# A change to a kernel

A Trainium2 kernel in raw Bass. Each change is traced through the code before it is run; then its result is given, and at the end why.

## The inputs

From the reference program:

~~~python
kernel_name = 'mk_decoder_postln_d4_seqx_r8_7c8a6e'
~~~

The reference program's inputs, by name, type and shape:

~~~text
x: float32 [32, 128, 128]
ctx_512: float32 [32, 77, 64]
L0_attn_Wq: float32 [128, 128]
L0_attn_Wk: float32 [128, 128]
L0_attn_Wv: float32 [128, 128]
L0_attn_Wo: float32 [128, 128]
L0_xattn_Wq: float32 [128, 128]
L0_xattn_bq: float32 [128]
L0_xattn_Wk: float32 [64, 128]
L0_xattn_bk: float32 [128]
L0_xattn_Wv: float32 [64, 128]
L0_xattn_bv: float32 [128]
L0_ffn_Wfc_s: float32 [128, 512]
L0_ffn_bfc_s: float32 [512]
L0_ffn_Wproj_s: float32 [512, 128]
L0_ffn_bproj_s: float32 [128]
L0_ffn_Wr: float32 [128, 8]
L0_ffn_Wfc: float32 [8, 128, 512]
L0_ffn_bfc: float32 [8, 512]
L0_ffn_Wproj: float32 [8, 512, 128]
L0_ffn_bproj: float32 [8, 128]
L1_attn_Wq: float32 [4, 128, 128]
L1_attn_Wk: float32 [4, 128, 128]
L1_attn_Wv: float32 [4, 128, 128]
L1_attn_Wo: float32 [4, 128, 128]
L1_attn_bo: float32 [4, 128]
L1_attn_ln1_g: float32 [4, 128]
L1_attn_ln1_b: float32 [4, 128]
L1_attn_W1: float32 [4, 128, 512]
L1_attn_b1: float32 [4, 512]
L1_attn_W2: float32 [4, 512, 128]
L1_attn_b2: float32 [4, 128]
L1_attn_ln2_g: float32 [4, 128]
L1_attn_ln2_b: float32 [4, 128]
L1_xattn_Wq: float32 [128, 128]
L1_xattn_Wkv: float32 [256, 64]
L1_xattn_Wo: float32 [128, 128]
L1_ffn_gate_w: float32 [8, 128]
L1_ffn_gate_b: float32 [8]
L1_ffn_w0: float32 [8, 256, 128]
L1_ffn_b0: float32 [8, 256]
L1_ffn_w1: float32 [8, 256, 128]
L1_ffn_b1: float32 [8, 256]
L1_ffn_w2: float32 [8, 128, 256]
L1_ffn_b2: float32 [8, 128]
L2_attn_Wq: float32 [128, 128]
L2_attn_bq: float32 [128]
L2_attn_Wk: float32 [128, 128]
L2_attn_bk: float32 [128]
L2_attn_Wv: float32 [128, 128]
L2_attn_bv: float32 [128]
L2_attn_Wo: float32 [128, 128]
L2_attn_bo: float32 [128]
L2_xattn_ln1_g: float32 [128]
L2_xattn_ln1_b: float32 [128]
L2_xattn_ln2_g: float32 [128]
L2_xattn_ln2_b: float32 [128]
L2_xattn_a1_wq: float32 [16, 128, 32]
L2_xattn_a1_wk: float32 [16, 128, 32]
L2_xattn_a1_wv: float32 [16, 128, 32]
L2_xattn_a1_li1_w: float32 [512, 128]
L2_xattn_a1_li1_b: float32 [128]
L2_xattn_a1_lnx_g: float32 [128]
L2_xattn_a1_lnx_b: float32 [128]
L2_xattn_a1_lny_g: float32 [128]
L2_xattn_a1_lny_b: float32 [128]
L2_xattn_a1_ln3_g: float32 [128]
L2_xattn_a1_ln3_b: float32 [128]
L2_xattn_a1_li2_w: float32 [128, 512]
L2_xattn_a1_li2_b: float32 [512]
L2_xattn_a1_li3_w: float32 [512, 128]
L2_xattn_a1_li3_b: float32 [128]
L2_xattn_a2_wq: float32 [16, 128, 32]
L2_xattn_a2_wk: float32 [16, 64, 32]
L2_xattn_a2_wv: float32 [16, 64, 32]
L2_xattn_a2_li1_w: float32 [512, 128]
L2_xattn_a2_li1_b: float32 [128]
L2_xattn_a2_lnx_g: float32 [128]
L2_xattn_a2_lnx_b: float32 [128]
L2_xattn_a2_lny_g: float32 [64]
L2_xattn_a2_lny_b: float32 [64]
L2_xattn_a2_ln3_g: float32 [128]
L2_xattn_a2_ln3_b: float32 [128]
L2_xattn_a2_li2_w: float32 [128, 512]
L2_xattn_a2_li2_b: float32 [512]
L2_xattn_a2_li3_w: float32 [512, 128]
L2_xattn_a2_li3_b: float32 [128]
L2_ffn_weight: float32 [128, 128]
L3_attn_W_q: float32 [128, 128]
L3_attn_b_q: float32 [128]
L3_attn_W_k: float32 [128, 128]
L3_attn_b_k: float32 [128]
L3_attn_W_v: float32 [128, 128]
L3_attn_b_v: float32 [128]
L3_attn_W_o: float32 [128, 128]
L3_attn_b_o: float32 [128]
L3_attn_rel_k_table: float32 [5, 8]
L3_attn_rel_v_table: float32 [5, 8]
L3_xattn_Wq: float32 [128, 128]
L3_xattn_bq: float32 [128]
L3_xattn_Wk: float32 [64, 128]
L3_xattn_bk: float32 [128]
L3_xattn_Wv: float32 [64, 128]
L3_xattn_bv: float32 [128]
L3_ffn_Wq: float32 [128, 128]
L3_ffn_Wk: float32 [128, 128]
L3_ffn_Wv: float32 [128, 128]
L3_ffn_Wo: float32 [128, 128]
L3_ffn_bo: float32 [128]
L3_ffn_Wr: float32 [128, 8]
L3_ffn_We1: float32 [8, 128, 512]
L3_ffn_be1: float32 [8, 512]
L3_ffn_We2: float32 [8, 512, 128]
L3_ffn_be2: float32 [8, 128]
L3_ffn_ln1_g: float32 [128]
L3_ffn_ln1_b: float32 [128]
L3_ffn_ln2_g: float32 [128]
L3_ffn_ln2_b: float32 [128]
~~~

## The kernel

This version passes the check below. Parts that the changes do not touch are left out, as marked.

~~~python
from contextlib import ExitStack
import concourse.bass as bass
from concourse import mybir
F32 = mybir.dt.float32
BF16 = mybir.dt.bfloat16
I32 = mybir.dt.int32
U32 = mybir.dt.uint32
ALU = mybir.AluOpType
ACT = mybir.ActivationFunctionType
AX_X = mybir.AxisListType.X
P = 128
BATCH = 32
CTX_LEN, CTX_DIM = 77, 64
CHAINS = 2
PER = 4
GROUP = CHAINS * PER
GROUPS = BATCH // GROUP
TOK = PER * P
CTOK = PER * CTX_LEN
HEADS = 16
EXPERTS = 8
# ... lines 22 to 24 left out
FRONT_ROWS, BACK_ROWS = (0, 1), (2, 3)
POOL_SUMS = (0, 1)
DEPTH = 4
SLOTS = 4
TOKENS = BATCH * P
ROW_BLOCK = 256
TILES = ROW_BLOCK // P
MOST = TOKENS // ROW_BLOCK
BLOCKS = 2 * TOKENS // ROW_BLOCK + EXPERTS - 1
ROWS = EXPERTS * TOKENS + TOKENS
ZEROING = 36
ROW = P + 1
PAIRS = 2 * TOKENS
OUT_COLS = 128 + 512
# ... lines 39 to 95 left out
        out.append(dict(name=tagged(name, g), group=g, entries=entries, column=at[name], width=columns(entries)[1],
                        freed=freed, block=None, outs=OUTS.get(name)))
# ... lines 98 to 123 left out
def tagged(name, g):
    return f"{name}#{g}"
# ... lines 126 to 128 left out
def sequence(part, g):
# ... lines 130 to 132 left out
        seq.append(dict(kind="norm", name=name, src=src, after=after, dst=dst, eps=1e-5, g=None, add=None, behind=None,
                        centred=False) | k)
        return ("normed", name)
    def mha(name, src, after, res, dst, **k):
        seq.append(dict(kind="mha", name=name, src=src, after=after, res=res, dst=dst, D=8, nk=P, mask=None,
                        rope=False, rel=False, kv=None, kv_after=None, bias=False, bo=None, post=False,
                        linear=False, wipes=False, wiped=None) | k)
        return ("residual", name)
    def xattn(name, after):
        seq.append(dict(kind="xattn", name=name, src=X, after=after))
        return ("residual", name)
    def mlp(name, src, after, res, dst, adds, **k):
        seq.append(dict(kind="mlp", name=name, src=src, after=after, res=res, dst=dst, adds=adds) | k)
        return ("residual", name)
    def route(name, base, src, after, **k):
        seq.append(dict(kind="route", name=name, base=base, src=src, after=after, glu=False) | k)
    def combine(name, src):
        seq.append(dict(kind="combine", name=name, src=src))
        return ("residual", name)
    if part in ("mixed 0", "mixed 1"):
# ... lines 153 to 183 left out
        seq.append(dict(kind="linear", name="L2_ffn", src=X, after=e))
# ... lines 185 to 197 left out
    for st in seq:
# ... lines 199 to 202 left out
        for k in ("after", "kv_after"):
            if st.get(k):
                st[k] = (st[k][0], tagged(st[k][1], g))
    return seq
MIXTURES = [dict(kind="experts", name="L0_ffn", part=0, route="L0_route", combine="L0_combine", shared=True,
                 act=ACT.Gelu_apprx_tanh, glu=False),
            dict(kind="experts", name="L1_ffn", part=1, route="L1_route", combine="L1_combine", shared=False,
# ... lines 210 to 226 stand in the diff
    return out
LANES = 2 * CHAINS
FLOWS = (0, 1, 2,)
PART_OF = {"L0_attn": 0, "L1_xattn": 1, "L2_attn": 2, "L2_a1": 2, "L2_a2": 2, "L3_attn": 2, "L3_ffn": 2}
def routing_steps(route, at, pairs):
# ... lines 232 to 242 left out
STEPS = {
# ... lines 244 to 256 left out
                (13, "squares", "L3_attn_ln"), (14, "variance", "L3_attn_ln")] + crossed_steps("L3_xattn", 16),
    "L3_ffn": HEAD + [(2, "keep", None), (13, "squares", "L3_ffn_ln1"), (14, "variance", "L3_ffn_ln1")]
    + routing_steps("L3_route", 15, 8),
}
def flow_visits(flow):
    if flow < 2:
        return [(("L0_attn", "L1_xattn")[flow], g, c) for g in range(GROUPS) for c in range(CHAINS)]
# ... lines 264 to 270 stand in the diff
    def __init__(self, flow):
        self.flow = flow
        self.visits = [(stage_of(name, g, "mha"), c) for name, g, c in flow_visits(flow)]
        last = max(slot for name, _, _ in flow_visits(flow)[-1:] for slot, _, _ in STEPS[name])
        self.ticks = range(-4, PER * (len(self.visits) - 1) + last // 2 + 1)
# ... lines 276 to 282 left out
        for v, (st, c) in enumerate(self.visits):
# ... lines 284 to 299 left out
def segments(seq):
    out, combine, norms, prev = [], None, [], None
    for st in seq:
# ... lines 303 to 311 left out
        out.append(dict(combine=combine, norms=norms, stage=st, prev=prev))
# ... lines 313 to 315 left out
        combine, norms, prev = None, [], st
    out.append(dict(combine=combine, norms=norms, stage=None, prev=prev))
    return out
def step(front):
    next(front, None)
def drain(front):
    for _ in front:
        pass
# ... lines 324 to 349 left out
    def made(self, label, key, by=1):
        self.counts[label] = self.counts.get(label, 0) + by
        assert (label, key) not in self.seen, (label, key)
        self.seen[(label, key)] = self.counts[label]
        return self.sem(label), by
    def have(self, label, key):
        assert not self.known or (label, key) in self.known, (label, key)
        return self.sem(label), self.known.get((label, key), 1)
# ... lines 358 to 363 left out
        before = self.tenant.get(i)
# ... lines 365 to 367 left out
    def where(self, tile):
        return self.place[tile]
def decoder(nc, io, known):
# ... lines 371 to 380 left out
    C = range(CHAINS)
    S = range(PER)
    groups_chains = [(g, c) for g in range(GROUPS) for c in C]
    items = [(c, s) for c in C for s in S]
    with ExitStack() as ctx:
# ... lines 386 to 388 left out
        banks = Banks(psum, {"flow": range(8), "scores": (0, 1, 2, 3), "turned": (4, 5), "attend": (6,), "wide": (7,),
                             "head": (4, 5), "first": (0, 1, 2), "second": (3, 4, 5),
                             "round": (0, 1, 2, 3, 6, 7), "sums": (4,), "rows": (5,),
                             "item_scores": (0, 1), "item_turned": (2,), "item_out": (3,), "layer": (4, 5, 6, 7)})
        small = sb("small", [P, small_cols])
        slots = [sb(f"slot{i}", [P, slot_cols]) for i in range(SLOTS)]
        def W(name, rows=P):
            name, g = untagged(name)
            if name in small_at:
                o, n = small_at[name]
                return small[0:rows, o:o + n]
            slot, o, n = big_at[name, g]
            return slots[slot][0:rows, o:o + n]
# ... lines 402 to 404 left out
        ident = sb("ident", [P, P])
        identb = sb("identb", [P, P], BF16)
        center = sb("center", [P, P])
        average = sb("average", [P, P])
# ... lines 409 to 412 left out
        eps = {1e-5: sb("eps5", [P, 1]), 1e-6: sb("eps6", [P, 1])}
# ... lines 414 to 422 left out
        B = {}
# ... lines 424 to 435 left out
        qd = [sb(f"qd{c}", [P, 4 * TOK]) for c in C]
# ... lines 437 to 444 left out
        work = sb("work", [P, 2, max(2048, 4 * TOK)])
        probs = [work[:, i, 0:2048].rearrange("p (r j t) -> p r j t", r=4, j=4) for i in range(2)]
        probsT = [sb(f"probsT{i}", [P, 4, 4, P]) for i in range(2)]
# ... lines 448 to 466 left out
        ALL = GROUPS * CHAINS
        chosen = sb("chosen", [P, ALL, 2, PER, EXPERTS], BF16)
        rank = sb("rank", [P, ALL, 2, PER])
        share = sb("share", [P, ALL, 2, PER])
# ... lines 471 to 482 left out
        before = sb("before", [P, P], BF16)
        onesb = sb("onesb", [P, P], BF16)
        back = [sb(f"back{c}", [P, 2, PER, P]) for c in C]
# ... lines 486 to 499 left out
        inner = [t[:].rearrange("p i s d -> p (i s d)")[:, TOK:2 * TOK] for t in back]
        outer = [t[:].rearrange("p i s d -> p (i s d)")[:, 0:TOK] for t in back]
        hidden = [inner[0], inner[1], B["k"][0][:], B["k"][1][:]]
        cross_probs = [B["sq"][c][:, 0:CTOK].rearrange("p (s k) -> p s k", s=PER) for c in C]
        cross_keys = {"L0_xattn": [qd[c][:, 2 * TOK:2 * TOK + CTOK] for c in C],
                      "L3_xattn": [B["k"][c][:, 0:CTOK] for c in C]}
# ... lines 506 to 511 stand in the diff
        w_small = ctx.enter_context(nc.semaphore("w_small"))
        cleared = ctx.enter_context(nc.semaphore("cleared"))
# ... lines 514 to 517 left out
        with nc.Block() as block:
            @block.sync
            def _(sp):
                sp.dma_start(small[:], io["w_small"]).then_inc(w_small, 16)
            @block.gpsimd
            def _(pool):
# ... lines 524 to 531 left out
                keep(ident, ALU.not_equal, 1.0, 0, -1, 1).then_inc(shaped, 1)
                keep(identb, ALU.not_equal, 1.0, 0, -1, 1).then_inc(shaped, 1)
                for name, back in (("causal", 0), ("far", -2)):
                    keep(mask[name], ALU.is_ge, MASKED, back, -1, 1).then_inc(shaped, 1)
                keep(after_mask, ALU.is_ge, 0.0, -1, -1, 1).then_inc(shaped, 1)
                keep(before, ALU.is_ge, 0.0, -1, 1, -1).then_inc(shaped, 1)
# ... lines 538 to 550 left out
                def link(ins):
                    step[0] += 1
                    ins.then_inc(setup_step, 1)
                    dve.wait_ge(setup_step, step[0])
# ... lines 555 to 612 left out
        made, have = ev.made, ev.have
        def input_of(after, c):
            label, name = after
            if label.endswith("_loaded"):
                g = untagged(name)[1]
                label = f"{label}{c}_{g % 2 if label[0] == 'c' else g}"
            return have(label, (name, c))
        def cols(ap, s):
            return ap[:, s * P:(s + 1) * P]
# ... lines 622 to 673 left out
        with nc.Block() as block:
            @block.tensor
            def _(pe):
# ... lines 677 to 681 left out
                def bank(tile, freed_by, kind="flow"):
                    b, before = banks.take(kind, tile, freed_by)
                    if before is not None:
                        pe.wait_ge(*have(*before))
                    return b
# ... lines 687 to 701 left out
                def centre(st, c, ring, i):
                    n, rows, w = st["name"], st.get("rows", P), st.get("cols", TOK)
                    if st["centred"]:
                        return
                    b = bank(("centred", n, c), ("normed", (n, c)), ring)
                    fill(b, waiting(c, i))
                    pe.wait_ge(*input_of(st["after"], c))
                    nc.tensor.matmul(b[0:rows, 0:w], (center if rows == P else center64)[:],
                                     B[st["src"]][c][0:rows, 0:w],
                                     start=True, stop=True).then_inc(*made("centred", (n, c)))
                def variance(st, c, ring, i):
                    n, rows, w = st["name"], st.get("rows", P), st.get("cols", TOK)
                    b = bank(("variance", n, c), ("log_var", (n, c)), ring)
                    if st["centred"]:
                        fill(b, waiting(c, i) + 1)
                    if untagged(n)[0] == "L2_ffn_ln" and c:
                        fill(b, 3)
                    pe.wait_ge(*have("squared", (n, c)))
                    nc.tensor.matmul(b[0:rows, 0:w], average[0:rows, 0:rows],
                                     B["sq"][c][0:rows, 0:w],
                                     start=True, stop=True).then_inc(*made("variance", (n, c)))
# ... lines 723 to 1345 left out
                        nc.tensor.matmul(b[:, 0:TOK], average[:], B["sq"][c][:], start=True, stop=True
                                         ).then_inc(*made("variance", (name, c)))
# ... lines 1348 to 1354 left out
                            nc.tensor.matmul(b[0:64, 0:TOK], layer_weight(i, g, "W" + a), B["hn"][c][:], start=True, stop=True
                                             ).then_inc(*made(a + "_raw", (n, c)))
# ... lines 1357 to 1360 left out
                            ins = nc.tensor.matmul(cols(b, s), cols(B["hn"][c], s), layer_weight(i, g, "Wlin"), start=True,
                                                   stop=True)
# ... lines 1363 to 1367 left out
                            ins = nc.tensor.matmul(cols(b, s), cols(B["hn"][c], s), layer_weight(i, g, "Wv"), start=True,
                                                   stop=True)
# ... lines 1370 to 1436 left out
                def flow(stage, second, then):
# ... lines 1438 to 1646 left out
                    def centre(norm, st, c):
                        norm = stage_of(norm, st["group"], "norm")
                        n, (rows, w) = norm["name"], extent(norm)
                        b = bank(("centred", n, c), ("centre_taken", (n, c)), "round")
                        pe.wait_ge(*input_of(norm["after"], c))
                        nc.tensor.matmul(b[0:rows, 0:w], (center if rows == P else center64)[:],
                                         spot(norm["src"], st["group"], c)[0:rows, 0:w], start=True, stop=True
                                         ).then_inc(*made("centred", (n, c)))
                    def variance(norm, st, c):
                        norm = stage_of(norm, st["group"], "norm")
                        n, (rows, w) = norm["name"], extent(norm)
                        b = bank(("variance", n, c), ("log_var", (n, c)), "round")
                        pe.wait_ge(*have("squared", (n, c)))
                        nc.tensor.matmul(b[0:rows, 0:w], average[0:rows, 0:rows], B["sq"][c][0:rows, 0:w],
                                         start=True, stop=True).then_inc(*made("variance", (n, c)))
# ... lines 1662 to 1739 left out
                    work = dict(keys=keys, queries=queries, values=values, diagonals=diagonals, out=output, centre=centre,
                                variance=variance, up=up, down=down, linear=ternary, x_keys=x_keys, x_queries=x_queries,
# ... lines 1742 to 1746 left out
                    for t in flow.ticks:
# ... lines 1748 to 1773 left out
                            warm(6, "round")
# ... lines 1775 to 1780 stand in the diff
                        combine(seg["combine"], c)
                        yield
                    for i, st in enumerate(seg["norms"]):
                        centred_in, variance_in = norm_rings(seg, c, i)
                        centre(st, c, centred_in, i)
                        yield
                        variance(st, c, variance_in, i)
                        yield
                    if not seg["norms"] and not seg["combine"]:
                        yield
# ... lines 1791 to 1797 stand in the diff
                    second = front(seg, 1)
                    crossing(seg, first, second)
                    if after is None:
                        drain(second)
                        break
                    first = front(after, 0)
# ... lines 1804 to 1810 left out
            def _(act):
# ... lines 1812 to 1817 left out
                def square(st, c):
                    n, rows, w = st["name"], st.get("rows", P), st.get("cols", TOK)
                    act.wait_ge(*(input_of(st["after"], c) if st["centred"] else have("centred", (n, c))))
                    src = B[st["src"]][c] if st["centred"] else banks.where(("centred", n, c))
                    nc.scalar.activation(B["sq"][c][0:rows, 0:w], src[0:rows, 0:w],
                                         ACT.Square).then_inc(*made("squared", (n, c)))
                def inverse_deviation(st, c):
                    n, rows, w = st["name"], st.get("rows", P), st.get("cols", TOK)
                    rs = B["rs"][c][0:rows, 0:w]
                    if st["behind"]:
                        act.wait_ge(*have("normed", (st["behind"], c)))
                    act.wait_ge(*have("variance", (n, c)))
                    nc.scalar.activation(rs, banks.where(("variance", n, c))[0:rows, 0:w], ACT.Ln,
                                         bias=eps[st["eps"]][0:rows], scale=float(P // rows)).then_inc(*made("log_var", (n, c)))
# ... lines 1832 to 2012 left out
                    def squares(src, after, name, c):
                        act.wait_ge(*have(*after))
                        nc.scalar.activation(B["sq"][c][:], src, ACT.Square).then_inc(*made("squared", (name, c)))
                    applied = {c: tagged("L0_ffn_ln", GROUPS - 1) for c in C}
                    def deviation(name, c):
                        act.wait_ge(*have("normed", (applied[c], c)))
                        applied[c] = name
                        act.wait_ge(*have("variance", (name, c)))
                        nc.scalar.activation(B["rs"][c][:], banks.where(("variance", name, c))[:, 0:TOK], ACT.Ln,
                                             bias=eps[1e-5][:]).then_inc(*made("log_var", (name, c)))
                        act.wait_ge(*have("log_var", (name, c)))
                        nc.scalar.activation(B["rs"][c][:], B["rs"][c][:], ACT.Exp, scale=-0.5
                                             ).then_inc(*made("rstd", (name, c)))
# ... lines 2026 to 2206 left out
                def flow(stage, second, then):
# ... lines 2208 to 2321 left out
                    def centre(norm, st, c):
                        norm = stage_of(norm, st["group"], "norm")
                        n, (rows, w) = norm["name"], extent(norm)
                        raw = banks.where(("centred", n, c))[0:rows, 0:w]
                        act.wait_ge(*have("centred", (n, c)))
                        nc.scalar.activation(B["sq"][c][0:rows, 0:w], raw, ACT.Square).then_inc(*made("squared", (n, c)))
                        nc.scalar.activation(spot(norm["dst"], st["group"], c)[0:rows, 0:w], raw, ACT.Copy
                                             ).then_inc(*made("centre_taken", (n, c)))
                    def squares(norm, st, c):
                        norm = stage_of(norm, st["group"], "norm")
                        n = norm["name"]
                        act.wait_ge(*input_of(norm["after"], c))
                        nc.scalar.activation(B["sq"][c][:], spot(norm["src"], st["group"], c), ACT.Square
                                             ).then_inc(*made("squared", (n, c)))
# ... lines 2336 to 2381 left out
                    def keep(_, st, c):
                        g = st["group"]
                        act.wait_ge(*input_of(("normed", tagged("L3_xattn_ln", g)), c))
                        act.dma_start(io["kept"][:, (g * CHAINS + c) * TOK:(g * CHAINS + c + 1) * TOK], B[st["src"]][c][:]
                                      ).then_inc(*made(f"kept{c}", (g, c), 16))
                    work = dict(keys=keys, values=values, centre=centre, squares=squares, variance=deviation, up=gelus,
# ... lines 2388 to 2392 left out
                    for t in flow.ticks:
# ... lines 2394 to 2409 left out
                        if prev and not keyed(prev[0]):
                            untangle(t - 1, *prev, FRONT_ROWS + BACK_ROWS)
# ... lines 2412 to 2417 stand in the diff
                        yield
                    for st in seg["norms"]:
# ... lines 2420 to 2423 left out
                    if not seg["norms"] and not seg["combine"]:
                        yield
# ... lines 2426 to 2432 stand in the diff
                    second = front(seg, 1)
                    crossing(seg, first, second)
                    if after is None:
                        drain(second)
                        break
                    first = front(after, 0)
# ... lines 2439 to 2445 left out
            def _(dve):
                linked = [0]
                def link(ins):
                    linked[0] += 1
                    ins.then_inc(*made("vector_step", linked[0]))
                    dve.wait_ge(*have("vector_step", linked[0]))
                V = nc.vector
                def apply(st, c):
                    n, rows, w = st["name"], st.get("rows", P), st.get("cols", TOK)
                    cen = (B[st["src"]][c] if st["centred"] else banks.where(("centred", n, c)))[0:rows, 0:w]
                    rs = B["rs"][c][0:rows, 0:w]
                    dst = B[st["dst"]][c][0:rows, 0:w]
                    dve.wait_ge(*have("rstd", (n, c)))
                    if untagged(n)[0] == "L3_ffn_ln1":
                        dve.wait_ge(*have(f"kept{c}", (st["group"], c)))
                    if st["g"] is None:
                        V.tensor_tensor(dst, cen, rs, ALU.mult).then_inc(*made("normed", (n, c)))
# ... lines 2463 to 2468 left out
                        V.tensor_scalar(dst, rs, gain, shift, ALU.mult, ALU.add).then_inc(*made("normed", (n, c)))
# ... lines 2470 to 2473 left out
                        V.scalar_tensor_tensor(dst, dst, shift, B[st["add"]][c][:], ALU.add,
                                               ALU.add).then_inc(*made("normed", (n, c)))
                    else:
                        V.tensor_scalar(dst, dst, shift, None, ALU.add).then_inc(*made("normed", (n, c)))
# ... lines 2478 to 2540 left out
                        V.tensor_scalar(B["hn"][c][:], raw, rel_col[:, 4:5], None, ALU.add)
                        V.tensor_scalar(B["hn2"][c][:], raw, rel_col[:, 5:6], None, ALU.add).then_inc(*made("vT", (n, c)))
# ... lines 2543 to 2603 left out
                    def add_residual(c):
                        b = banks.where(("proj", n, c))[:, 0:TOK]
                        dve.wait_ge(*have("proj", (n, c)))
                        if st["bo"]:
                            bo = out_bias[untagged(n)[0]][:] if untagged(n)[0] in out_bias else W(st["bo"])
                            V.scalar_tensor_tensor(B[st["dst"]][c][:], b, bo, B[st["res"]][c][:], ALU.add,
                                                   ALU.add).then_inc(*made("residual", (n, c)))
                        else:
                            V.tensor_tensor(B[st["dst"]][c][:], b, B[st["res"]][c][:], ALU.add
                                            ).then_inc(*made("residual", (n, c)))
# ... lines 2614 to 2762 left out
                    def add_residual(c):
                        b = banks.where(("proj", n, c))[:, 0:TOK]
                        dve.wait_ge(*have("proj", (n, c)))
                        if st["bo"]:
                            bo = out_bias[untagged(n)[0]][:] if untagged(n)[0] in out_bias else W(st["bo"])
                            V.scalar_tensor_tensor(B[st["dst"]][c][:], b, bo, B[st["res"]][c][:], ALU.add,
                                                   ALU.add).then_inc(*made("residual", (n, c)))
                        else:
                            V.tensor_tensor(B[st["dst"]][c][:], b, B[st["res"]][c][:], ALU.add
                                            ).then_inc(*made("residual", (n, c)))
# ... lines 2773 to 2882 left out
                    def apply_norm(name, src, dst, c, gain=None):
                        dve.wait_ge(*have("rstd", (name, c)))
                        if gain is None:
                            V.tensor_tensor(dst, src, B["rs"][c][:], ALU.mult).then_inc(*made("normed", (name, c)))
                            return
                        link(V.scalar_tensor_tensor(dst, src, W(gain + "_g"), B["rs"][c][:], ALU.mult, ALU.mult))
                        V.tensor_scalar(dst, dst, W(gain + "_b"), None, ALU.add).then_inc(*made("normed", (name, c)))
# ... lines 2890 to 2892 left out
                        V.scalar_tensor_tensor(stream_of[g, c], banks.where(("proj", n, c))[:, 0:TOK], W(f"L1_{i}_bo"),
                                               layer_input(g, c, i), ALU.add, ALU.add).then_inc(*made("residual", (n, c)))
# ... lines 2895 to 2904 left out
                        V.tensor_tensor(B[f"x{g}"][c][:], y, B[f"x{g}"][c][:], ALU.add).then_inc(*made("residual", (n, c)))
# ... lines 2906 to 3157 left out
                def experts(st, second, then):
# ... lines 3159 to 3170 left out
                    else:
                        list_blocks(st)
                        if st["part"] not in FLOWS:
                            last = next(x for x in seq if x["name"] == tagged(st["route"], GROUPS - 1))
                            for c in C:
                                drain(divide(last, c))
# ... lines 3177 to 3190 left out
                    def rows(k):
                        dve.wait_ge(*have("expert", (n, k)))
                        if k >= 2:
                            dve.wait_ge(*have(f"placed{k % 2}", (n, k - 2, TILES - 1)))
                        dve.wait_ge(*have("place", (n, k)))
                        V.tensor_tensor(dest[:, k % 2], place[k % 3], held[:, 1, k], ALU.add).then_inc(*made("dest", (n, k)))
                        V.tensor_tensor(yrow[k % 2], banks.where(("expert", n, k))[:, 0:ROW_BLOCK].rearrange("p (s d) -> p s d", s=TILES),
                                        E(st, k, "b2").unsqueeze(1).to_broadcast([P, TILES, P]), ALU.add
                                        ).then_inc(*made("rows", (n, k)))
                    take(0)
# ... lines 3201 to 3206 stand in the diff
                            rows(k - 1)
                    step(then)
                    step(then)
                def combine(st, c):
                    n, g = st["name"], st["group"]
                    q = g * CHAINS + c
                    dve.wait_ge(*have(f"gathered{c}", (n, c)))
# ... lines 3214 to 3219 left out
                    ins.then_inc(*made("mixed", (n, c)))
                    dve.wait_ge(*have("proj", (n, c)))
                    V.tensor_tensor(B["u"][c][:], banks.where(("proj", n, c))[:, 0:TOK], B[st["src"]][c][:], ALU.add
                                    ).then_inc(*made("residual", (n, c)))
                def linear(st, second, then):
                    for c in C:
# ... lines 3226 to 3228 left out
                        V.tensor_tensor(B["u"][c][:], banks.where(("proj", st["name"], c))[:, 0:TOK], B[st["src"]][c][:], ALU.add
                                        ).then_inc(*made("residual", (st["name"], c)))
                def flow(stage, second, then):
# ... lines 3232 to 3239 left out
                    def row_max(t, st, c, s, rows):
                        n, nk = st["name"], st["nk"]
                        m = rowmax[t % 2]
                        if rows == FRONT_ROWS and item(t - 2) and not keyed(item(t - 2)[0]):
                            before, b, i = item(t - 2)
# ... lines 3245 to 3324 left out
                            ins = V.tensor_tensor(cols(B[HEADS_OUT[st["part"]]][c], s), t1, by[:, 0, :], ALU.mult)
# ... lines 3326 to 3399 left out
                    def add_residual(_, st, c):
                        n, g = st["name"], st["group"]
                        b = banks.where(("proj", n, c))[:, 0:TOK]
                        dve.wait_ge(*have("proj", (n, c)))
                        if st["bo"]:
                            bo = out_bias[untagged(n)[0]][:] if untagged(n)[0] in out_bias else W(st["bo"])
                            V.scalar_tensor_tensor(B[st["dst"]][c][:], b, bo, spot(st["res"], g, c), ALU.add,
                                                   ALU.add).then_inc(*made("residual", (n, c)))
                        else:
                            V.tensor_tensor(B[st["dst"]][c][:], b, spot(st["res"], g, c), ALU.add
                                            ).then_inc(*made("residual", (n, c)))
# ... lines 3411 to 3493 left out
                    work = dict(keys=keys, queries=queries, values=near_values, diagonals=diagonals, out=add_residual,
                                variance=apply_norm, down=add_mlp, linear=ternary, x_keys=x_keys, x_queries=x_queries,
# ... lines 3496 to 3501 left out
                    for t in flow.ticks:
                        now, prev, past, before = item(t), item(t - 1), item(t - 2), item(t - 3)
# ... lines 3504 to 3522 left out
                        others(2 * t + 1)
                        if flow.flow == 0 and t in (4, 5, 12, 13):
# ... lines 3525 to 3530 stand in the diff
                        combine(seg["combine"], c)
                        yield
                    for st in seg["norms"]:
# ... lines 3534 to 3536 left out
                    if not seg["norms"] and not seg["combine"]:
                        yield
# ... lines 3539 to 3545 stand in the diff
                    crossing(seg, first, second)
                    if after is None:
                        drain(second)
                        break
                    first = front(after, 0)
# ... lines 3551 to 3557 left out
            def _(pool):
                linked, summed = [0], []
                def link(ins):
                    linked[0] += 1
                    ins.then_inc(*made("pool_step", linked[0]))
                    pool.wait_ge(*have("pool_step", linked[0]))
                def kept_late(flow, t, st, c, s):
                    n, nk = st["name"], st["nk"]
                    for r in BACK_ROWS:
                        pool.wait_ge(*have("probsT", (n, c, s, r)))
                        before, b, i = flow.item(t - 2)
                        pool.wait_ge(*have("attended", (before["name"], b, i)))
# ... lines 3570 to 3668 left out
            def _(sp):
# ... lines 3670 to 3682 left out
                def load_weights(i, p):
# ... lines 3684 to 3688 left out
                    if p["block"]:
                        name, k = p["block"]
                        row = sp.value_load(table[0:1, 0, k:k + 1], min_val=0, max_val=(EXPERTS - 1) * P)
# ... lines 3692 to 3703 left out
                def load_outs(i):
                    if i >= 2:
                        sp.wait_ge(*have(f"outs_kept{i % 2}", i - 2))
# ... lines 3707 to 3712 left out
                def keep_outs(i):
                    sp.wait_ge(*have("outs_centred", i))
                    sp.dma_start(io["w_outs"][:, i * OUT_COLS:(i + 1) * OUT_COLS], outs[i % 2]
                                 ).then_inc(*made(f"outs_kept{i % 2}", i, 16))
                def load_rows(name, k):
                    row = sp.value_load(table[0:1, 1, k:k + 1], min_val=0, max_val=ROWS - ROW_BLOCK)
                    if k >= 2:
                        sp.wait_ge(*have("xturn_raw", (name, k - 2)))
                    if k >= 2:
# ... lines 3722 to 3745 stand in the diff
                    n = ROWS // ZEROING
                    sp.dma_start(io["expert_rows"][i * n:(i + 1) * n, :].rearrange("(p r) d -> p (r d)", p=P),
                                 slots[SLOTS - 1][:, 0:n // P * ROW]).then_inc(*made("rows_zeroed", i, 16))
                load_context(1)
                for g in range(1, GROUPS):
# ... lines 3751 to 3756 left out
                load_outs(3)
                keep_outs(2)
# ... lines 3759 to 3766 stand in the diff
                        sp.wait_ge(*have("listed", st["name"]))
                        last = tagged(st["route"], GROUPS - 1)
                    if p["name"] == tagged("L1_0", 0):
                        for h in range(2):
                            sp.wait_ge(*have(f"outs_kept{h}", DEPTH - 2 + h))
# ... lines 3772 to 3774 left out
                    if p["block"]:
                        name, k = p["block"]
                        if k == 0:
                            for c in C:
                                sp.wait_ge(*have(f"scattered{c}", (last, c, 1, PER - 1)))
# ... lines 3780 to 3798 stand in the diff
        if known:
            assert nums == list(range(nums[0], nums[0] + len(nums)))
# ... lines 3801 to 3912 left out
def kernel(**inputs):
# ... lines 3914 to 3925 left out
    def program(known):
# ... lines 3927 to 3929 left out
        io["expert_rows"] = nc.dram_tensor("expert_rows", (ROWS, ROW), F32, kind="Internal").ap()
        io["w_outs"] = nc.dram_tensor("w_outs", (P, DEPTH * OUT_COLS), F32, kind="Internal").ap()
# ... lines 3932 to 3939 left out
~~~

## The check

Each version is built for the chip and then run in the instruction-level simulator with its race detector on. The run must end, and the outputs must be finite and agree with the reference within bounds. A version can fail by a data race, a semaphore race, a deadlock, NaN or inf, wrong values, a read of memory that it has not written, or a refusal by the build. The simulator fills memory that was never written with NaN and refuses most reads of bytes that still belong to an earlier tile.

## Change 1, to the kernel above

~~~diff
--- before.py
+++ after.py
@@ -210,17 +210,18 @@
                  act=ACT.Silu, glu=True),
             dict(kind="experts", name="L3_ffn", part=2, route="L3_route", combine="L3_combine", shared=False,
                  act=ACT.Gelu, glu=False)]
+NORMS_BEHIND = (("L0_ffn_ln",), ("L1_ffn_ln",), ("L3_ffn_ln2", "L3_ffn_ln"))
 def whole():
     out = []
     for part in range(len(MIXTURES) + 1):
-        if part in (1, 2):
-            for g in range(GROUPS):
-                out += sequence(f"mixed {part - 1}", g)
+        if part:
+            out.append(dict(kind="combines", name=f"combines{part - 1}", mixture=MIXTURES[part - 1],
+                            norms=NORMS_BEHIND[part - 1]))
         if part == 1:
             out.append(dict(kind="layers", name="L1_layers"))
         if part in FLOWS:
             out.append(dict(kind="flow", name=f"flow{part}", flow=part))
-        for g in range(GROUPS) if part not in FLOWS else ():
+        for g in range(GROUPS) if part not in FLOWS and part < len(MIXTURES) else ():
             out += sequence(part, g)
         if part < len(MIXTURES):
             out.append(MIXTURES[part])
@@ -264,7 +265,8 @@
     return [(name, LANES // CHAINS * turn + lane // CHAINS, lane % CHAINS) for turn in range(GROUPS * CHAINS // LANES)
             for name in ("L2_attn", "L2_a1", "L2_a2", "L3_attn", "L3_ffn") for lane in range(LANES)]
 SEQ = whole()
-PARTS = {(st["name"], st["kind"]): st for part in range(len(MIXTURES)) for g in range(GROUPS) for st in sequence(part, g)}
+PARTS = {(st["name"], st["kind"]): st for part in (*range(len(MIXTURES) + 1), "mixed 0", "mixed 1")
+         for g in range(GROUPS) for st in sequence(part, g)}
 def stage_of(name, g, *kinds):
     return next(PARTS[tagged(name, g), kind] for kind in kinds if (tagged(name, g), kind) in PARTS)
 class Flow:
@@ -506,6 +508,16 @@
         cross_values = {"L0_xattn": vx, "L3_xattn": [t.rearrange("p (s f) -> p s f", s=PER) for t in inner]}
         cross_turned = {"L0_xattn": [qd[c][:, TOK:2 * TOK].rearrange("p (s f) -> p s f", s=PER) for c in C],
                         "L3_xattn": [t.rearrange("p (s f) -> p s f", s=PER) for t in outer]}
+        turned_back = [t[:].rearrange("p i s d -> p (i s d)") for t in back] + \
+            [qd[c][:, i * 2 * TOK:(i + 1) * 2 * TOK] for c in C for i in range(2)]
+        turned_back = [t.rearrange("p (i s d) -> p i s d", i=2, s=PER) for t in turned_back]
+        flat = [t[:].rearrange("p r j t -> p (r j t)") for t in probsT]
+        weighing = [flat[i][:, j * 2 * TOK:(j + 1) * 2 * TOK].rearrange("p (i s d) -> p i s d", i=2, s=PER)
+                    for i in range(2) for j in range(2)]
+        summed_rows = [work[:, 0, i * TOK:(i + 1) * TOK] for i in range(4)]
+        norm_squares = [[B["sq"][c][:] for c in C], [work[:, 1, c * TOK:(c + 1) * TOK] for c in C]]
+        norm_scales = [[B["rs"][c][:] for c in C], [work[:, 1, (2 + c) * TOK:(3 + c) * TOK] for c in C]]
+        kept_rows = [B[n][c] for n in ("y", "hn", "hn2", "z") for c in C]
         diag_top = [B["y"][c][:, PER * 32:PER * 48].rearrange("p (s i) -> p s i", s=PER) for c in C]
         key_bias = {n: tcol[:, 4 + 2 * i:6 + 2 * i] for i, n in enumerate(("L2_attn", "L3_attn"))}
         xcol = [lcol[c][:, 0:3 * PER].rearrange("p (i s) -> p i s", i=3) for c in C]
@@ -1775,6 +1787,44 @@
                         others(2 * t + 1)
                     step(then)
                     step(then)
+                def combines(stage, second, then):
+                    drain(second)
+                    combine = stage["mixture"]["combine"]
+                    def mix(k):
+                        g, c = groups_chains[k]
+                        n = tagged(combine, g)
+                        b = bank(("proj", n, c), ("residual", (n, c)))
+                        pe.wait_ge(*have("weighing", (n, c)))
+                        pe.wait_ge(*have(f"gathered{k % 6}", (n, c)))
+                        for s in S:
+                            for i in range(2):
+                                ins = nc.tensor.matmul(cols(b, s), turned_back[k % 6][:, i, s, :], weighing[k % 4][:, i, s, :],
+                                                       start=(i == 0), stop=(i == 1))
+                        ins.then_inc(*made("proj", (n, c)))
+                    def centre(i, k):
+                        g, c = groups_chains[k]
+                        norm = stage_of(stage["norms"][i], g, "norm")
+                        b = bank(("centred", norm["name"], c), ("normed", (norm["name"], c)))
+                        pe.wait_ge(*input_of(norm["after"], c))
+                        nc.tensor.matmul(b[:], center[:], summed_rows[k % 4], start=True, stop=True
+                                         ).then_inc(*made("centred", (norm["name"], c)))
+                    def variance(i, k):
+                        g, c = groups_chains[k]
+                        n = tagged(stage["norms"][i], g)
+                        b = bank(("variance", n, c), ("log_var", (n, c)))
+                        pe.wait_ge(*have("squared", (n, c)))
+                        nc.tensor.matmul(b[:], average[:], norm_squares[i][c], start=True, stop=True
+                                         ).then_inc(*made("variance", (n, c)))
+                    for j in range(ALL + 2 * len(stage["norms"])):
+                        if j < ALL:
+                            mix(j)
+                        for i in range(len(stage["norms"])):
+                            if 0 <= j - 1 - 2 * i < ALL:
+                                centre(i, j - 1 - 2 * i)
+                            if 0 <= j - 2 - 2 * i < ALL:
+                                variance(i, j - 2 - 2 * i)
+                    step(then)
+                    step(then)
                 heads = dict(mha=mha_head, xattn=xattn_head, route=route_head)
                 def front(seg, c):
                     if seg["combine"]:
@@ -1791,7 +1841,7 @@
                         yield
                     if seg["stage"] and seg["stage"]["kind"] in heads:
                         yield from heads[seg["stage"]["kind"]](seg["stage"], c)
-                bodies = dict(mha=mha, xattn=xattn, mlp=mlp, linear=linear, route=route, experts=experts, layers=layers, flow=flow)
+                bodies = dict(mha=mha, xattn=xattn, mlp=mlp, linear=linear, route=route, experts=experts, layers=layers, flow=flow, combines=combines)
                 warm(40)
                 first = front(segs[0], 0)
                 for seg, after in zip(segs, segs[1:] + [None]):
@@ -2412,6 +2462,34 @@
                         others(2 * t + 1)
                     step(then)
                     step(then)
+                def combines(stage, second, then):
+                    drain(second)
+                    def squares(i, k):
+                        g, c = groups_chains[k]
+                        n = tagged(stage["norms"][i], g)
+                        act.wait_ge(*have("centred", (n, c)))
+                        nc.scalar.activation(norm_squares[i][c], banks.where(("centred", n, c))[:], ACT.Square
+                                             ).then_inc(*made("squared", (n, c)))
+                    def deviation(i, k):
+                        g, c = groups_chains[k]
+                        norm = stage_of(stage["norms"][i], g, "norm")
+                        n = norm["name"]
+                        if g:
+                            act.wait_ge(*have("normed", (tagged(stage["norms"][i], g - 1), c)))
+                        act.wait_ge(*have("variance", (n, c)))
+                        nc.scalar.activation(norm_scales[i][c], banks.where(("variance", n, c))[:], ACT.Ln,
+                                             bias=eps[norm["eps"]][:]).then_inc(*made("log_var", (n, c)))
+                        act.wait_ge(*have("log_var", (n, c)))
+                        nc.scalar.activation(norm_scales[i][c], norm_scales[i][c], ACT.Exp, scale=-0.5
+                                             ).then_inc(*made("rstd", (n, c)))
+                    for j in range(ALL + 2 * len(stage["norms"])):
+                        for i in range(len(stage["norms"])):
+                            if 0 <= j - 1 - 2 * i < ALL:
+                                squares(i, j - 1 - 2 * i)
+                            if 0 <= j - 2 - 2 * i < ALL:
+                                deviation(i, j - 2 - 2 * i)
+                    step(then)
+                    step(then)
                 heads = dict(mha=mha_head, xattn=xattn_head, route=route_head)
                 def front(seg, c):
                     if seg["combine"]:
@@ -2426,7 +2504,7 @@
                         yield
                     if seg["stage"] and seg["stage"]["kind"] in heads:
                         yield from heads[seg["stage"]["kind"]](seg["stage"], c)
-                bodies = dict(mha=mha, xattn=xattn, mlp=mlp, linear=linear, route=route, experts=experts, layers=layers, flow=flow)
+                bodies = dict(mha=mha, xattn=xattn, mlp=mlp, linear=linear, route=route, experts=experts, layers=layers, flow=flow, combines=combines)
                 tables(common)
                 first = front(segs[0], 0)
                 for seg, after in zip(segs, segs[1:] + [None]):
@@ -3201,6 +3279,8 @@
                     for k in range(BLOCKS + 1):
                         if k + 1 < BLOCKS:
                             take(k + 1)
+                        if 8 <= k < 12:
+                            weigh(st["combine"], k - 8)
                         if k < BLOCKS and st["glu"]:
                             gated(k)
                         if k:
@@ -3525,6 +3605,50 @@
                             centre_outs((4, 5, 12, 13).index(t))
                     step(then)
                     step(then)
+                def weigh(combine, k):
+                    g, c = groups_chains[k]
+                    if k >= 4:
+                        before, b = groups_chains[k - 4]
+                        dve.wait_ge(*have("proj", (tagged(combine, before), b)))
+                    V.tensor_tensor(weighing[k % 4].rearrange("p i s d -> p (i s) d"),
+                                    ident[:].unsqueeze(1).to_broadcast([P, 2 * PER, P]),
+                                    share[:, k].rearrange("p i s -> p (i s)").unsqueeze(2).to_broadcast([P, 2 * PER, P]),
+                                    ALU.mult).then_inc(*made("weighing", (tagged(combine, g), c)))
+                def combines(stage, second, then):
+                    drain(second)
+                    combine = stage["mixture"]["combine"]
+                    def add_residual(k):
+                        g, c = groups_chains[k]
+                        n = tagged(combine, g)
+                        if k >= 4:
+                            before, b = groups_chains[k - 4]
+                            dve.wait_ge(*have("centred", (tagged(stage["norms"][-1], before), b)))
+                        dve.wait_ge(*have("proj", (n, c)))
+                        V.tensor_tensor(summed_rows[k % 4], banks.where(("proj", n, c))[:], B[f"x{g}"][c][:], ALU.add
+                                        ).then_inc(*made("residual", (n, c)))
+                    def apply_norm(i, k):
+                        g, c = groups_chains[k]
+                        norm = stage_of(stage["norms"][i], g, "norm")
+                        n, cen = norm["name"], banks.where(("centred", norm["name"], c))[:]
+                        dve.wait_ge(*have("rstd", (n, c)))
+                        if norm["g"] is None:
+                            V.tensor_tensor(B[f"x{g}"][c][:], cen, norm_scales[i][c], ALU.mult).then_inc(*made("normed", (n, c)))
+                            return
+                        row = summed_rows[k % 4]
+                        link(V.scalar_tensor_tensor(row, cen, W(norm["g"] + "_g"), norm_scales[i][c], ALU.mult, ALU.mult))
+                        dve.wait_ge(*have(f"kept_back{k}", (g, c)))
+                        V.scalar_tensor_tensor(row, row, W(norm["g"] + "_b"), kept_rows[k][:], ALU.add, ALU.add
+                                               ).then_inc(*made("normed", (n, c)))
+                    for j in range(ALL + 2 * len(stage["norms"])):
+                        if j < ALL:
+                            add_residual(j)
+                        if j + 4 < ALL:
+                            weigh(combine, j + 4)
+                        for i in range(len(stage["norms"])):
+                            if 0 <= j - 2 - 2 * i < ALL:
+                                apply_norm(i, j - 2 - 2 * i)
+                    step(then)
+                    step(then)
                 heads = dict(mha=mha_head, xattn=xattn_head, route=route_head)
                 def front(seg, c):
                     if seg["combine"]:
@@ -3539,7 +3663,7 @@
                         yield
                     if seg["stage"] and seg["stage"]["kind"] in heads:
                         yield from heads[seg["stage"]["kind"]](seg["stage"], c)
-                bodies = dict(mha=mha, xattn=xattn, mlp=mlp, linear=linear, route=route, experts=experts, layers=layers, flow=flow)
+                bodies = dict(mha=mha, xattn=xattn, mlp=mlp, linear=linear, route=route, experts=experts, layers=layers, flow=flow, combines=combines)
                 first = front(segs[0], 0)
                 for seg, after in zip(segs, segs[1:] + [None]):
                     second = front(seg, 1)
@@ -3722,24 +3846,22 @@
                         sp.wait_ge(*have("place", (name, k - 2)))
                     sp.dma_start(xblock[k % 2], io["expert_rows"][bass.ds(row, ROW_BLOCK), :].rearrange("(s p) d -> p s d", p=P)
                                  ).then_inc(*made(f"block_loaded{k % 2}", (name, k), 16))
-                def take_back(st, g):
-                    for c in C:
-                        q = g * CHAINS + c
-                        if g:
-                            sp.wait_ge(*have("proj", (tagged(st["combine"], g - 1), c)))
-                        elif c == 0:
-                            for k in (BLOCKS - 2, BLOCKS - 1):
-                                sp.wait_ge(*have(f"placed{k % 2}", (st["name"], k, TILES - 1)))
-                        sp.dma_start(back[c][:].rearrange("p i s d -> p (i s) d"),
-                                     io["pair_rows"][2 * q * TOK:2 * (q + 1) * TOK, :].rearrange("(t p) d -> p t d", p=P)
-                                     ).then_inc(*made(f"gathered{c}", (tagged(st["combine"], g), c), 16))
-                def kept_back(g):
-                    for c in C:
-                        if g:
-                            sp.wait_ge(*have("normed", (tagged("L3_ffn_ln2", g - 1), c)))
-                        sp.wait_ge(*have(f"kept{c}", (g, c)))
-                        sp.dma_start(B["y"][c][:], io["kept"][:, (g * CHAINS + c) * TOK:(g * CHAINS + c + 1) * TOK]
-                                     ).then_inc(*made(f"kept_back{c}", (g, c), 16))
+                def take_back(st, k):
+                    g, c = groups_chains[k]
+                    if k >= 6:
+                        before, b = groups_chains[k - 6]
+                        sp.wait_ge(*have("proj", (tagged(st["combine"], before), b)))
+                    elif k == 0:
+                        for last in (BLOCKS - 2, BLOCKS - 1):
+                            sp.wait_ge(*have(f"placed{last % 2}", (st["name"], last, TILES - 1)))
+                    sp.dma_start(turned_back[k % 6].rearrange("p i s d -> p (i s) d"),
+                                 io["pair_rows"][2 * k * TOK:2 * (k + 1) * TOK, :].rearrange("(t p) d -> p t d", p=P)
+                                 ).then_inc(*made(f"gathered{k % 6}", (tagged(st["combine"], g), c), 16))
+                def kept_back(k):
+                    g, c = groups_chains[k]
+                    sp.wait_ge(*have(f"kept{c}", (g, c)))
+                    sp.dma_start(kept_rows[k][:], io["kept"][:, k * TOK:(k + 1) * TOK]
+                                 ).then_inc(*made(f"kept_back{k}", (g, c), 16))
                 load(0)
                 load_context(0)
                 for i in range(ZEROING):
@@ -3759,8 +3881,8 @@
                 keep_outs(3)
                 contexts = {tagged("L0_ffn_shared", 0): (2, 3, 4, 5), tagged("L1_3_mlp", GROUPS - 2): (6, 7, 8, 9)}
                 contexts[tagged("L2_a2_mlp", 0)] = (2 * GROUPS + 2, 2 * GROUPS + 3)
-                returns = {tagged("L1_1_mlp", 0): [(MIXTURES[0], g) for g in range(GROUPS)],
-                           tagged("L2_a2_qk", 0): [(MIXTURES[1], g) for g in range(GROUPS)]}
+                returns = {tagged("L1_1_mlp", 0): [(MIXTURES[0], k) for k in range(ALL)],
+                           tagged("L2_a2_qk", 0): [(MIXTURES[1], k) for k in range(ALL)]}
                 for i, p in enumerate(stream):
                     if p["block"] and p["block"][1] == 0:
                         st = next(st for st in MIXTURES if st["name"] == p["block"][0])
@@ -3780,19 +3902,19 @@
                             load_rows(name, 0)
                         if k + 1 < BLOCKS:
                             load_rows(name, k + 1)
-                        if k == 3 and st["combine"] == "L3_combine":
-                            kept_back(0)
-                    for mixture, g in returns.get(p["name"], ()):
-                        take_back(mixture, g)
-                take_back(MIXTURES[2], 0)
-                for g in range(GROUPS):
-                    if g + 1 < GROUPS:
-                        take_back(MIXTURES[2], g + 1)
-                        kept_back(g + 1)
-                    for c in C:
-                        sp.wait_ge(*have("normed", (tagged("L3_ffn_ln", g), c)))
-                        sp.dma_start(io["out"][:, g * GROUP * P + c * TOK:g * GROUP * P + (c + 1) * TOK], B[f"x{g}"][c][:]
-                                     ).then_inc(*made(f"stored{c}", (g, c), 16))
+                        if 3 <= k < 3 + ALL and st["combine"] == "L3_combine":
+                            kept_back(k - 3)
+                    for mixture, k in returns.get(p["name"], ()):
+                        take_back(mixture, k)
+                for k in range(6):
+                    take_back(MIXTURES[2], k)
+                for k in range(ALL):
+                    if k + 6 < ALL:
+                        take_back(MIXTURES[2], k + 6)
+                    g, c = groups_chains[k]
+                    sp.wait_ge(*have("normed", (tagged("L3_ffn_ln", g), c)))
+                    sp.dma_start(io["out"][:, k * TOK:(k + 1) * TOK], B[f"x{g}"][c][:]
+                                 ).then_inc(*made(f"stored{c}", (g, c), 16))
                 for c in C:
                     sp.wait_ge(*have(f"stored{c}", (GROUPS - 1, c)))
         nums = sorted(s.num for s in ev.sems.values())
~~~

### Trace

1. Hunks in order.
   - `whole()`: one `combines` stage per mixture replaces the `mixed` sequences and part 3. `PARTS` gains part 3 and both mixed parts.
   - Buffers: `turned_back` (6 slots over `back` and `qd`), `weighing` (4 over `probsT`), `summed_rows` (4 in `work[:,0]`), `norm_squares`/`norm_scales` (`sq`, `rs`, `work[:,1]`), `kept_rows` (8 over y, hn, hn2, z).
   - TensorE `combines`: mix, centre, variance, on the default `"flow"` ring of 8 banks.
   - ScalarE `combines`: squares and deviation.
   - VectorE: `weigh` in expert blocks 8 to 11; `combines` with `add_residual` and `apply_norm`.
   - SP: `take_back(st, k)` on `gathered0..5`, `kept_back(k)` on `kept_back0..7`, `returns`, and the final store loop.

2. Sizes. GROUP is 8, GROUPS 4, ALL 8, TOK 512. `back[c]` holds 2·4·128 = 1024 elements, one slot. `qd[c]` holds 2048, two slots. `probsT[i]` holds 2048, two `weighing` slots. `work[:,0]` holds four rows of 512, and `work[:,1]` holds two squares plus two scales. Four tensors times two chains give 8 kept rows. All views fit with no new allocation. The outer `work` is still the tensor here; the dict called `work` is local to `flow`.

3. Mix arithmetic. `lhsT` is `turned_back[:, i, s, :]`, token by feature, and the moving operand is `ident` times share, a diagonal token by token. The product is feature by token, scaled per token: the wanted transposed sum. Each `s` column runs i=0 with start, then i=1 with stop, before the next `s`. Does a later start in that bank spoil an earlier column? The Trainium skill (PSUM) says `first_mm` clears bits, not data, over the bank; the earlier columns are already complete. Values stand.

4. Gather slots. Copies k=0..5 use slots 0..5; k=6 waits `proj` of k=0, and k=7 that of k=1. `gathered0` reaches 16 at k=0 and 32 at k=6, the second issued only after mix(0) consumed the first, so two copies never share the count in flight. Copy k=0 waits `placed` for blocks 37 and 38 (BLOCKS is 64+7 = 39). Those follow the expert matmuls, which on TensorE follow the flow's matmuls that read `hidden`, which lies partly in `back`. Copies 1..5 issue later on the same sequencer, so the waits cover `qd` too.

5. Weighing slots. In the experts, k=8..11 writes slots 0..3 without a wait. Could the previous mixture's mixes 4..7 still read them? VectorE waited their `proj` in `add_residual`. In the stage, `weigh(j+4)` follows `add_residual(j)` and waits `proj` of j. Trips j=0..3 make weighing 4..7, and j=4 and later make none. Mix(4) needs weighing 4, made after proj 0. No cycle. The flow's attention reads of `probsT` precede the expert matmuls on TensorE, whose results VectorE has waited for.

6. Bank ring with one norm: three takes a trip over eight banks, slack of more than two trips. With two norms, trip j takes proj(j), cen0(j-1), var0(j-2), cen1(j-3), var1(j-4): positions 5j to 5j+4. The tenant eight back of cen0(j-1) is cen1(j-5), freed by its `normed`, which VectorE makes in trip j-1 after var1(j-5) of that trip. For var1(j-4) it is cen0(j-2), freed by `normed` in VectorE's trip j. Is that circular? It needs proj(j), cen0(j-1) and var0(j-2), all issued earlier in TensorE's trip j. For cen1(j-3) it is proj(j-1), freed by residual. No wait points forward.

7. Row reuse. `add_residual(k)` for k>=4 waits the last norm's `centred` of k-4. With two norms that centre is in TensorE trip k-1, before mix(k). `apply_norm(0,k)` overwrites the row in place only after `rstd`, which follows the first centre's read. The next centre waits `input_of(norm["after"], c)`; the `after` strings are in lines left out. The link separates the two VectorE operations on the row.

8. ScalarE reuse. `squares(i, j-1)` overwrites the chain's squares of j-3. `deviation(i, j-3)` in the previous trip waited that variance, so the read is finished. `deviation` for g>0 waits the same norm's `normed` at g-1, the last reader of `norm_scales[i][c]`. For g=0, old `rs` readers on VectorE precede its `add_residual`, which the first centre likely waits for, and that centre precedes variance. Ordered.

9. Leaving `combines1` directly into `flow2`, does the flow write `work`, `probsT` or `qd` too early? TensorE has issued every mix and centre before its flow matmuls, and the Trainium skill (TensorE) states that matmuls start and complete in program order. An engine writing probabilities after waiting on a flow matmul is therefore behind those reads. `norm_scales[1]` is unused with one norm.

10. Kept rows. `kept_back(k-3)` fires at L3 blocks 3..10, and each row is written once, on its own semaphore. Previously only y was written there. Are hn, hn2 and z still live? At block 0 SP waits `scattered` for the last route on both chains, so routing is past. The aliases shown name y (`diag_top`), k, sq, qd and back; `hidden` uses `back` and `B["k"]`. Definitions of `xblock`, `yrow` and `xturn` are left out, so any aliasing to hn, hn2 or z cannot be read; the printed lines show none.

11. SP blocking. At `L1_1_mlp` the two late copies wait proj of mixes 0 and 1. These need the experts' weighing and gathers 0 and 1, already issued. At the end `take_back(6)` waits proj 0, then the store of k=0 waits `normed`. Column k·TOK equals g·1024 + c·512. `L3_ffn_ln2` needs kept rows, all issued in the expert stream. No cycle.

12. Operands. The broadcast multiply in `weigh` reads SBUF only; `apply_norm` and `add_residual` each take one PSUM input. ScalarE writes SBUF. `norm["g"] + "_g"` goes to `W`, which untags; the stored form of `g` is left out. `applied` still names `L0_ffn_ln` group 3, which `combines0` makes.

13. Weighing up. No printed line yields a fault. The riskiest new access is SP's early write into hn, hn2 and z during the L3 blocks; the `scattered` wait at block 0 is its printed guard, with hidden aliases the remaining doubt. Next is the cen0/var1 bank ring, closed in step 6. The forecast is a pass; a race on those rows would be the likeliest alternative.

Verdict before the run: it passes the check (chance of passing: 70 in 100).

### Result

The version passed the check. It also gave the right result on a Trainium2 chip.

## Why change 1 passed

A near version failed with a semaphore race:

~~~text
SemaphoreRace: PE (I-4317) waits for semaphore $125 gathered0 >= 16, which can be met by SP (I-57663) (incremented it to 16) and also by SP (I-57667) (incremented it to 48): on hardware the wait may pass after either.
~~~

From that version to this one:

~~~diff
--- before.py
+++ after.py
@@ -1796,5 +1796,5 @@
                         b = bank(("proj", n, c), ("residual", (n, c)))
                         pe.wait_ge(*have("weighing", (n, c)))
-                        pe.wait_ge(*have(f"gathered{c}", (n, c)))
+                        pe.wait_ge(*have(f"gathered{k % 6}", (n, c)))
                         for s in S:
                             for i in range(2):
@@ -3637,5 +3637,5 @@
                         row = summed_rows[k % 4]
                         link(V.scalar_tensor_tensor(row, cen, W(norm["g"] + "_g"), norm_scales[i][c], ALU.mult, ALU.mult))
-                        dve.wait_ge(*have(f"kept_back{c}", (g, c)))
+                        dve.wait_ge(*have(f"kept_back{k}", (g, c)))
                         V.scalar_tensor_tensor(row, row, W(norm["g"] + "_b"), kept_rows[k][:], ALU.add, ALU.add
                                                ).then_inc(*made("normed", (n, c)))
@@ -3857,10 +3857,10 @@
                     sp.dma_start(turned_back[k % 6].rearrange("p i s d -> p (i s) d"),
                                  io["pair_rows"][2 * k * TOK:2 * (k + 1) * TOK, :].rearrange("(t p) d -> p t d", p=P)
-                                 ).then_inc(*made(f"gathered{c}", (tagged(st["combine"], g), c), 16))
+                                 ).then_inc(*made(f"gathered{k % 6}", (tagged(st["combine"], g), c), 16))
                 def kept_back(k):
                     g, c = groups_chains[k]
                     sp.wait_ge(*have(f"kept{c}", (g, c)))
                     sp.dma_start(kept_rows[k][:], io["kept"][:, k * TOK:(k + 1) * TOK]
-                                 ).then_inc(*made(f"kept_back{c}", (g, c), 16))
+                                 ).then_inc(*made(f"kept_back{k}", (g, c), 16))
                 load(0)
                 load_context(0)
~~~

The easiest place to break was the completion count of the gathers. `take_back` now lets six copies be in flight: only `if k >= 6:` waits for an earlier `proj`. Each copy adds 16 by `made(f"gathered{k % 6}", ...)`, so copies 0 to 5 count on six different semaphores. The slot's second copy, k=6 or 7, is issued only after `proj` of k=0 or 1, and that mix had already waited for the first copy.

The near version counted by chain, `gathered{c}`. Copies k=0, 2 and 4 then shared `gathered0` with nothing between them. The message says so: PE's wait for `gathered0 >= 16` can be met by I-57663, which brought it to 16, and by I-57667, which brought it to 48, the third increment. Those are likely copies k=0 and k=4.

The rule is in the message and on the skill's DMA page: two DMAs in flight on one semaphore can fill each other's count, so where each copy is waited for separately, each in-flight slot needs its own. The old kernel also used `gathered{c}`, but waited for the previous group's `proj` on the same chain, so one copy per chain was in flight. `kept_back{k}` follows the same rule; the near version also counted it by chain, as `kept_back{c}`, but the message names only `gathered0`.

The trace in hindsight. The forecast was right. Step 4 decided it: `gathered0` "reaches 16 at k=0 and 32 at k=6", the second issued after mix(0), so two copies never share a count. Step 10 adds that each kept row is written once "on its own semaphore".

One figure is false: step 4 writes BLOCKS as 64+7, but `2 * TOKENS // ROW_BLOCK` is 32, so the sum is 32+7 = 39; its blocks 37 and 38 and its conclusion stand. Steps 7, 10 and 12 rested partly on left-out lines: the `after` strings, the definitions of `xblock`, `yrow` and `xturn`, and the stored `g`. The check passing settles for the simulator that the early write into hn, hn2 and z meets no live data there. Step 13 ranked that write riskiest, above the gather count that the near run shows failing.

To carry over. When a change lets more DMA copies be issued ahead, count the copies that can be in flight on each completion semaphore: where each copy is waited for separately, each in-flight slot needs its own, and its next copy's increment must be ordered after the wait on the first count, or after the first copy's increments.
